# A change to a kernel

A Trainium2 kernel in raw Bass. Each change is traced through the code before it is run; then its result is given, and at the end why.

## The inputs

From the reference program:

~~~python
kernel_name = 'mk_macaron_d2_jaxref_r8_69f16f'
~~~

The reference program's inputs, by name, type and shape:

~~~text
L0_attn_x: float32 [16, 256, 128]
L0_attn_w_qkv: float32 [384, 128]
L0_attn_w_proj: float32 [128, 128]
L0_ffn_W_r: float32 [128, 128]
L0_ffn_W_k: float32 [128, 128]
L0_ffn_W_v: float32 [128, 128]
L0_ffn_mu_r: float32 [128]
L0_ffn_mu_k: float32 [128]
L1_attn_Wq: float32 [128, 128]
L1_attn_bq: float32 [128]
L1_attn_Wk: float32 [128, 128]
L1_attn_Wv: float32 [128, 128]
L1_attn_bv: float32 [128]
L1_attn_Wo: float32 [128, 128]
L1_attn_bo: float32 [128]
L1_attn_lna_w: float32 [128]
L1_attn_lnb_w: float32 [128]
L1_attn_lnc_w: float32 [8]
L1_attn_lnd_w: float32 [8]
L1_attn_lq_w: float32 [8, 8]
L1_attn_lq_b: float32 [8]
L1_attn_lk_w: float32 [8, 8]
L1_attn_lk_b: float32 [8]
L1_attn_lv_w: float32 [8, 8]
L1_attn_lv_b: float32 [8]
L1_attn_threshold: float32 []
L1_attn_temp_base: float32 []
L1_attn_factor: float32 []
L1_ffn_Wr: float32 [128, 8]
L1_ffn_br: float32 [8]
L1_ffn_W1: float32 [8, 128, 256]
L1_ffn_b1: float32 [8, 256]
L1_ffn_W2: float32 [8, 256, 128]
L1_ffn_b2: float32 [8, 128]
~~~

## The kernel

This version passes the check below. Parts that the changes do not touch are left out, as marked.

~~~python
from contextlib import ExitStack
import numpy as np
import concourse.bass as bass
from concourse import mybir
F32 = mybir.dt.float32
BF16 = mybir.dt.bfloat16
I32 = mybir.dt.int32
ALU = mybir.AluOpType
ACT = mybir.ActivationFunctionType
AX = mybir.AxisListType
P = 128
B, T, C = 16, 256, 128
H, HD = 16, 8
NT = T // P
# ... lines 15 to 17 left out
GT = GB * NT
NG = B // GB
# ... lines 20 to 25 stand in the diff
FIRST = NG - 2
ND = FIRST + AHEAD + 1
# ... lines 28 to 31 left out
QT = 4
QUADS = (SLOTS + QT - 1) // QT
MIN_SIZE, MAX_ITER = 64, 3
UP_WIN, DOWN_WIN, UP_DIFF, DOWN_DIFF = 1.1, 0.9, 0.05, 0.001
# ... lines 36 to 42 stand in the diff
SC = HD ** -0.25
INV_SQRT = HD ** -0.5
ROWS_QK = 9 * HD
ROW_WIN = ROWS_QK
ROW_MAX = ROWS_QK + 1
ROWS_P1 = ROWS_QK + 1
ROWS_P2 = ROW_MAX + 6
HP = H // 2
NGV = H // HG
PLANE = C * T
ROWS_T = 8 * HD
PARTS = (3, 3, 2)
W_Q0, W_K0, W_V0, W_P0, W_R, W_K, W_V, W_Q1, W_O1, W_K1, W_V1 = range(11)
def macaron_kernel(nc, a, out):
    ctx = ExitStack()
    with ctx:
        def sb(name, shape, dt=F32):
            return ctx.enter_context(nc.sbuf_tensor(name, shape, dt))
# ... lines 61 to 63 left out
        def head(hp, u):
            s, j = hp // 4, hp % 4
            return H // 2 + 2 * ((j + 2) % 4) + s if u else 2 * j + s
# ... lines 67 to 80 left out
        def sem(name):
            if name not in made:
                made[name] = ctx.enter_context(nc.semaphore(name))
            return made[name]
# ... lines 85 to 111 left out
        ident = sb("ident", [P, P])
        ident_b = sb("ident_b", [P, P], BF16)
# ... lines 114 to 119 stand in the diff
        pos_row = sb("pos_row", [P, T])
        pos_col = sb("pos_col", [P, NT])
# ... lines 122 to 131 left out
        mix = sb("mix", [P, 8, T])
        dy, xr, xk, er, rec, kr, ka, gated = [mix[:, i, :] for i in range(8)]
# ... lines 134 to 150 stand in the diff
        rstd_k = sb("rstd_k", [P, GT])
        qk32 = sb("qk32", [P, 2, T])
# ... lines 153 to 159 stand in the diff
        hln = sb("hln", [P, GT * H])
        hrs = sb("hrs", [P, GT * H])
# ... lines 162 to 172 left out
        s_sum = sb("s_sum", [P, NT, H])
        s_u = sb("s_u", [P, NT, H])
# ... lines 175 to 239 left out
        ahead_b = k_const[:, 0:P]
# ... lines 241 to 246 left out
        ps_q = pb("ps_q", [P, 2, 512])
        ps_k = pb("ps_k", [P, 2, 512])
        ps_o = pb("ps_o", [P, 2, 512])
# ... lines 250 to 255 stand in the diff
        scr_k = nc.dram_tensor("scr_k", (B, 3 * PLANE), BF16, kind="Internal").ap()
# ... lines 257 to 263 left out
        def on_all(src, dims):
            return bass.AP(src.tensor, 0, [[0, P]] + dims)
        def col(j):
            return cols[:, j:j + 1]
# ... lines 268 to 275 stand in the diff
            if isinstance(j, int):
# ... lines 277 to 300 left out
        def within(n, low, high):
            return not isinstance(n, int) or low <= n <= high
# ... lines 303 to 312 left out
        def mix2(b):
            return place(mix_order, 2, b, (2, 6))
# ... lines 315 to 385 left out
        def _(sp):
# ... lines 387 to 418 left out
            sp.wait_ge(sem("consts"), MASK_CONSTS)
# ... lines 420 to 428 left out
            def hold():
                sp.sem_inc(sem("held"), 1)
# ... lines 431 to 483 left out
            def fast_operands(f, b, p, half):
                sp.wait_ge(sem("fast_scores"), (f + B - 1) * HP)
# ... lines 486 to 529 left out
            sp.sem_inc(sem("fast_parts_out"), 32)
            sp.sem_inc(sem("K_out"), 48 * GB)
            sp.sem_inc(sem("parts_out"), 16)
            sp.sem_inc(sem("k_parts_out"), 48)
            def causal_operands(f, p, half):
# ... lines 535 to 540 left out
                if not isinstance(f, int) or f >= 2:
                    sp.wait_ge(sem("fast_scores"), (f - 1) * HP)
# ... lines 543 to 564 left out
            sp.wait_ge(sem("consts"), CONSTS + 7)
# ... lines 566 to 628 left out
        def _(pool):
            done = [0]
            def const(ins):
                ins.then_inc(sem("consts"), 1)
                done[0] += 1
                pool.wait_ge(sem("consts"), done[0])
            def select(t, op, fill, base, pattern, step):
                const(pool.affine_select(out=t, in_=t, compare_op=op, fill=fill, base=base, pattern=pattern,
                                         channel_multiplier=step))
            const(pool.memset(ident[:, :], 0.0))
            select(ident[:, :], ALU.not_equal, 1.0, 0, [[-1, P]], 1)
# ... lines 640 to 646 stand in the diff
            for t in (block_mask, tri):
                const(pool.memset(t[:, :, :], 1.0))
            for p in range(2):
                const(pool.memset(v_st[p][:, :, :, :], 0.0))
                const(pool.memset(v_heads(p)[:, :, :, HD:HD + 1], 1.0))
            select(ident_b[:, :], ALU.not_equal, 1.0, 0, [[-1, P]], 1)
            select(mask_q[:, :], ALU.is_ge, MASKED, 0, [[0, 2], [-1, P]], 1)
            select(mask_k[:, :], ALU.is_ge, MASKED, 0, [[0, 2], [1, P]], -1)
            for j in range(3):
                select(k_const[:, :], ALU.not_equal, 1.0, -(ROW_MAX + 2 * j), [[0, T]], 1)
                select(sel_l[:, :], ALU.not_equal, 1.0, -(ROW_MAX + 2 * j + 1), [[0, P]], 1)
            def masks():
                select(block_mask[:, :, :], ALU.is_ge, 0.0, 0, [[-HD, H], [0, HD]], 1)
                select(block_mask[:, :, :], ALU.is_ge, 0.0, HD - 1, [[HD, H], [0, HD]], -1)
                select(behind[:, :], ALU.is_gt, 0.0, 0, [[-1, P]], 1)
                select(tri[:, :, :], ALU.is_gt, 0.0, 0, [[1, EXP], [-1, EXP]], 0)
                const(pool.iota(pos_row[:, :], pattern=[[1, T]], base=0, channel_multiplier=0,
                                allow_small_or_imprecise_dtypes=True))
# ... lines 665 to 673 stand in the diff
            def mix_step(i, l):
# ... lines 675 to 682 left out
            def mix_add(i, b):
                pool.wait_ge(sem("F_gated"), i + 1)
# ... lines 685 to 723 left out
            def causal_keep(n, hp):
                g, j = hp * 2 // HG, hp * 2 % HG
                pool.wait_ge(sem("fast_exp"), n * HP + hp + 1 + 2)
# ... lines 727 to 731 left out
            def causal_round(n, p, half):
# ... lines 733 to 747 left out
                if second:
                    mix_step(mix2(n - 2), norm3(n - 2))
# ... lines 750 to 753 left out
                if second:
                    mix_square(mix2(n - 2))
                    mix_gate(mix2(n - 2))
# ... lines 757 to 760 left out
                if second:
                    mix_add(mix2(n - 2), n - 2)
            pool.sem_inc(sem("F_x"), 1)
            mix_step(mix1(0), norm1(0))
            masks()
            mix_square(mix1(0))
# ... lines 767 to 773 stand in the diff
            mix_step(mix1(2), norm1(2))
# ... lines 775 to 783 left out
            ffn(mix2(B - 2), norm3(B - 2), B - 2)
            ffn(mix2(B - 1), norm3(B - 1), B - 1)
# ... lines 786 to 882 left out
            def fast_focus():
                pool.sem_inc(sem("query_t"), 1)
                pool.sem_inc(sem("fast_q_new"), B)
# ... lines 886 to 930 left out
        def _(act):
# ... lines 932 to 935 left out
            def rsqrt(pre, n, per, var, tmp, res, scale=1.0):
                act.wait_ge(named(pre, "_mom"), (n * per + per) * (2 if per > 1 else 1))
                act.activation(tmp, var, ACT.Ln, scale=scale, bias=EPS).then_inc(named(pre, "_rstd"), 1)
                act.wait_ge(named(pre, "_rstd"), before(pre, "_rstd") + n * 2 + 1)
                act.activation(res, tmp, ACT.Exp, scale=-0.5).then_inc(named(pre, "_rstd"), 1)
            def token_norm(l, mv, lnv, rstd):
                rsqrt("T", l, NT, mv[:, 0:NT, 1], lnv[:, 0:NT], rstd[:, 0:NT])
            def ffn_tokens(i, l, bank):
# ... lines 944 to 946 left out
                copy(y_t[:, 1:T + 1], MIX_BANK[bank][:, 0:T]).then_inc(sem("T_ytc"), 1)
            def ffn_hidden(i, bank):
                act.wait_ge(sem("F_rk"), i + 1)
                if not isinstance(i, int) or i:
                    act.wait_ge(sem("F_gated"), i)
# ... lines 952 to 956 left out
                act.activation(er[:, :], er[:, :], ACT.Exp, scale=-1.0).then_inc(sem("F_ln"), 1)
                act.wait_ge(sem("F_ln"), i * 3 + 2)
                act.activation(er[:, :], er[:, :], ACT.Ln, bias=1.0).then_inc(sem("F_ln"), 1)
            def ffn_sigmoid(i):
                act.wait_ge(sem("F_sum"), i + 1)
                act.activation(rec[:, :], er[:, :], ACT.Exp, scale=-1.0).then_inc(sem("F_rec"), 1)
# ... lines 963 to 967 left out
            def split(n, s):
                act.wait_ge(sem("qk32"), (n + B) * 2 + 2)
                copy(parts[:, 0:s, 0, :], qk32[:, 0:s, :]).then_inc(sem("part_hi"), 1)
                act.wait_ge(sem("part_rest"), n + B + 1)
                copy(parts[:, 0:s, 1, :], rest[:, 0:s, :]).then_inc(sem("part_mid"), 1)
            def causal_front(n, l):
# ... lines 974 to 977 left out
                copy(qk32[:, 0, :], ps_m[:, 1, 0:T], INV_SQRT).then_inc(sem("qk32"), 1)
                copy(qk32[:, 1, :], ps_m[:, 1, T:2 * T]).then_inc(sem("qk32"), 1)
                split(n, 2)
            def focus_front(n, f):
# ... lines 982 to 986 left out
                copy(qk32[:, 0, :], ps_m[:, 0, 0:T]).then_inc(sem("qk32"), 2)
                split(n, 1)
            def maxima(n, causal):
                if causal:
                    act.wait_ge(sem("ml_m"), n + 1)
                    act.activation(ml[:, :, 1, :], ml[:, :, 0, :], ACT.Exp, bias=-CLIP).then_inc(sem("ml_l"), 1)
# ... lines 993 to 998 left out
            def exps(n, causal):
                w = 3 * P if causal else 2 * T
                for h in range(H):
# ... lines 1002 to 1005 left out
                    act.activation(e_buf[g % 2][:, h % HG, 0:w], ps_k[:, h % 2, 0:w], ACT.Exp)\
# ... lines 1007 to 1011 left out
            def evacuate(n, g):
                act.wait_ge(sem("values_done"), n * (H // HG) + g + 1 + 2)
                copy(o_sb[:, g, :], ps_o[:, g % 2, (g // 2) * T:(g // 2 + 1) * T]).then_inc(sem("o_evac"), 1)
# ... lines 1015 to 1017 left out
            def causal_parts(f):
                act.wait_ge(sem("G_qk"), f + 1)
                copy(qk32[:, 0, :], ps_m[:, 0, 0:T], INV_SQRT).then_inc(sem("qk32"), 1)
                copy(qk32[:, 1, :], ps_m[:, 0, T:2 * T]).then_inc(sem("qk32"), 1)
                act.wait_ge(sem("qk32"), f * 2 + 2)
# ... lines 1023 to 1030 stand in the diff
                    act.wait_ge(sem("fast_v"), f)
                copy(v_tok[:, :, :, :].rearrange("p t h d -> p (t h d)"), ps_m[:, 0, 0:T]).then_inc(sem("G_vc"), 1)
            def causal_exps(n, hp):
# ... lines 1034 to 1036 left out
                act.wait_ge(sem("fast_scores"), n * HP + hp + 1)
                act.activation(e_buf[g % 2][:, hp * 2 % HG:hp * 2 % HG + 2, 0:3 * P], ps_k[:, :, 0:3 * P],
                               ACT.Exp, bias=SHIFT).then_inc(sem("fast_exp"), 1)
            def evacuate_heads(n):
                act.wait_ge(sem("fast_values"), n * NGV + NGV + 2)
                act.wait_ge(sem("fast_o_t"), n + 1)
# ... lines 1043 to 1049 stand in the diff
            def causal_out(b):
                act.wait_ge(sem("A_ott"), b + 1)
                copy(o_t[:, :], ps_m[:, 1, 0:T]).then_inc(sem("A_otc"), 1)
            def causal_round(n, p, half):
                before, first, second, ahead = within(n, 1, B), within(n, 0, B - 4), within(n, 2, B), within(n, 0, B - 3)
                causal_exps(n, 0)
                if before:
                    evacuate_heads(n - 1)
                if first:
                    ffn_tokens(mix1(n + 3), norm1(n + 3), 0)
                if before:
                    max_exps(n - 1)
                causal_exps(n, 1)
                causal_exps(n, 2)
                if first:
                    ffn_hidden(mix1(n + 3), 0)
                causal_exps(n, 3)
                if second:
                    ffn_tokens(mix2(n - 2), norm3(n - 2), 1)
# ... lines 1069 to 1073 left out
                if isinstance(n, int) and n == B - 2:
# ... lines 1075 to 1080 left out
                if second:
                    ffn_hidden(mix2(n - 2), 1)
# ... lines 1083 to 1105 left out
            def mix_logits(m, pre="M"):
                act.wait_ge(named(pre, "_lmax"), before(pre, "_lmax") + turn(m) + 1)
                to = lexp_s[part((m - ND) // 2)][:, m % 2 * GT:m % 2 * GT + GT, :] if chosen(m) else lexp[:, 0:GT, :]
                act.activation(to, eq_[:, :, 0, :], ACT.Exp).then_inc(named(pre, "_lexp"), 1)
# ... lines 1110 to 1114 left out
            def hidden(m, e):
                act.wait_ge(sem("M_out"), m * EXP + tiles_past(m, QUADS) + e + 1)
                for f in range(NF):
                    j = e * NF + f
                    act.wait_ge(sem("M_h"), m * EXP * NF + tiles_past(m, SLOTS) + j + 1)
                    bank = (ps_q, ps_k)[j % 4 // 2][:, j % 2, :]
# ... lines 1121 to 1189 left out
            def pair_exps(n, hp):
# ... lines 1191 to 1193 left out
                act.wait_ge(sem("fast_scores"), (n + B) * HP + hp + 1)
                act.activation(e_buf[g % 2][:, hp * 2 % HG:hp * 2 % HG + 2, :], (ps_q, ps_k)[hp % 2][:, :, :],
                               ACT.Exp).then_inc(sem("fast_exp"), 1)
# ... lines 1197 to 1265 left out
            act.sem_inc(sem("exp_done"), 2)
            act.sem_inc(sem("M_relu"), 4)
            act.sem_inc(sem("fast_exp"), 2)
            act.sem_inc(sem("fast_evac"), 1)
            act.sem_inc(sem("G_vc"), 1)
# ... lines 1271 to 1299 left out
            act.activation(temps[:, Q_SC, :], temps[:, T_LN, :], ACT.Exp, scale=-0.5).then_inc(sem("setup_scalar"), 1)
# ... lines 1301 to 1385 left out
        def _(pe):
# ... lines 1387 to 1394 left out
            def ffn_hidden(i, bank):
                pe.wait_ge(sem("F_mix"), i * 2 + 2)
                bank = MIX_BANK[bank]
# ... lines 1398 to 1400 left out
                mm(bank[:, 0:T], w_t[:, W_K, :], xk[:, :], start=True, stop=True).then_inc(sem("F_rk"), 1)
# ... lines 1402 to 1412 left out
            def causal_front(n, l):
# ... lines 1414 to 1417 left out
                for t in range(NT):
                    last = mm(ps_o[:, 0, t * P:(t + 1) * P], z_t[:, t * P:(t + 1) * P], w_t[:, W_V0, :],
# ... lines 1420 to 1425 left out
            def values_front(f):
                pe.wait_ge(sem("qk32"), f * 2 + 2)
                for t in range(NT):
# ... lines 1429 to 1455 stand in the diff
                for u in range(2):
                    h, o = head(hp, u), ps_k[:, u, :]
                    mm(o[:, 0:P], k[0:ROWS_P1, h, P:2 * P], q[0:ROWS_P1, h, P:2 * P], start=True, stop=True)
                    last = mm(o[:, P:3 * P], k[0:ROWS_P1, h, 0:P], q[0:ROWS_P1, h, :], start=True, stop=True)
                last.then_inc(sem("fast_scores"), 1)
            def causal_values(n, p, g):
                pe.wait_ge(sem("causal_kept"), n * HP + (g + 1) * HG // 2)
# ... lines 1463 to 1465 left out
                for kt in range(NT):
                    for j in range(HG):
                        h = in_group(g, j)
                        at, low = VW * column_tile(h), h // (H // 2) * T
                        if kt:
                            last = mm(ps_o[at:at + VW, 0, low + P:low + T], v_st[p][:, kt, h, :], e_buf[g % 2][:, j, 0:P],
                                      start=False, stop=True, tile_position=(0, at), skip_group_check=True)
                        else:
                            last = mm(ps_o[at:at + VW, 0, low:low + T], v_st[p][:, kt, h, :],
                                      e_buf[g % 2][:, j, P:3 * P], start=g == 0, stop=False, tile_position=(0, at),
                                      skip_group_check=True)
                last.then_inc(sem("fast_values"), 1)
            def sums_t():
                for t in range(NT):
# ... lines 1480 to 1492 stand in the diff
                    last = tr(ps_m[:, 1, t * P:(t + 1) * P], o_tok[:, t, :, :].rearrange("p h d -> p (h d)"))
# ... lines 1494 to 1500 left out
            def value_sums(n, p):
                if not isinstance(n, int) or n >= 1:
# ... lines 1503 to 1509 left out
            def causal_round(n, p, half):
                before, first, second, ahead = within(n, 1, B), within(n, 0, B - 4), within(n, 2, B), within(n, 0, B - 3)
                b = n - 1
                for hp in range(HP):
                    row_scores(n, p, half, hp)
                    causal_scores(n, p, hp)
# ... lines 1516 to 1523 stand in the diff
                    elif hp == 1:
                        if isinstance(n, int) and n == B - 1:
# ... lines 1526 to 1528 left out
                    elif hp == 2:
                        if first:
                            ffn_hidden(mix1(n + 3), 0)
# ... lines 1532 to 1540 stand in the diff
                            ffn_out(mix1(n + 3), 0)
                    elif hp == 4:
# ... lines 1543 to 1545 left out
                    elif hp == 5:
                        if before:
                            causal_project(b)
                        if ahead:
                            if first:
                                pe.wait_ge(sem("F_gated"), mix1(n + 3) + 1)
# ... lines 1552 to 1554 left out
                        if second:
                            ffn_hidden(mix2(n - 2), 1)
                    elif hp == 6:
# ... lines 1558 to 1583 left out
            def maxima_scores(n, p, causal):
                pe.wait_ge(sem("operands_in"), n * 64 + 64)
                q, k = q_st[p], k_st[p]
                for h in range(H):
                    pe.wait_ge(sem("max_done"), n * H + h + 1)
                    o = ps_q[:, h % 2, :]
                    if causal:
                        mm(o[:, P:3 * P], ident_b[:, :], mask_q[:, :], start=True, stop=False, skip_group_check=True)
                        mm(o[:, 0:2 * P], q[0:ROWS_P1, h, P:2 * P], k[0:ROWS_P1, h, :], start=False, stop=False,
                           skip_group_check=True)
# ... lines 1594 to 1608 left out
            def products(n, p, causal):
# ... lines 1610 to 1633 left out
                for h in range(H):
                    pe.wait_ge(sem("exp_done"), n * H + h + 1)
                    o = ps_k[:, h % 2, :]
                    if causal:
                        mm(o[:, 0:2 * P], ident_b[:, :], mask_k[:, :], start=True, stop=False, skip_group_check=True)
                        mm(o[:, 0:P], k[0:ROWS_P2, h, P:2 * P], q[0:ROWS_P2, h, P:2 * P], start=False, stop=False,
                           skip_group_check=True)
                        last = mm(o[:, P:3 * P], k[0:ROWS_P2, h, 0:P], q[0:ROWS_P2, h, :], start=False, stop=True,
                                  skip_group_check=True)
# ... lines 1643 to 1704 left out
            def hidden(m, u, e):
                for f in range(NF):
                    j = e * NF + f
                    pe.wait_ge(sem("M_relu"), m * EXP * NF + tiles_past(m, SLOTS) + j + 1)
                    bank = (ps_q, ps_k)[j % 4 // 2][:, j % 2, :]
# ... lines 1710 to 1727 left out
            def key_product(g, w, free, at):
                pe.wait_ge(sem(free), at)
# ... lines 1730 to 1836 left out
            def pair_scores(n, p, half, hp):
                pe.wait_ge(sem("fast_exp"), (n + B) * HP + hp + 1)
                if hp == 0:
                    pe.wait_ge(sem(f"fast_operands_in_{p}"), half * 128 + 128 - B // 2 * 64)
                bank = (ps_q, ps_k)[hp % 2]
                for t in range(NT):
                    for u in range(2):
                        at, h = slice(64 * u, 64 * u + ROWS_T), head(hp, u) % HP
                        last = mm(bank[:, u, t * T:(t + 1) * T], k_st[p][at, h, t * P:(t + 1) * P], q_st[p][at, h, :],
                                  start=True, stop=True, tile_position=(64 * u, 0))
                last.then_inc(sem("fast_scores"), 1)
            def fast_values(n, p, g):
                pe.wait_ge(sem("fast_exp"), (n + B) * HP + (g + 1) * HG // 2 + 2)
# ... lines 1850 to 1852 left out
                for kt in range(NT):
                    for j in range(HG):
                        h = in_group(g, j)
                        at, low = VW * column_tile(h), h // (H // 2) * T
                        last = mm(ps_o[at:at + VW, p, low:low + T], v_st[p][:, kt, h, :],
                                  e_buf[g % 2][:, j, kt * T:(kt + 1) * T], start=g == 0 and kt == 0, stop=kt == NT - 1,
                                  tile_position=(0, at), skip_group_check=True)
                last.then_inc(sem("fast_values"), 1)
            def back_tokens(n, b, it):
                pe.wait_ge(sem("fast_evac"), n + B + 1 + 1)
# ... lines 1863 to 1869 stand in the diff
                    last = tr(ps_m[:, 1, t * P:(t + 1) * P], o_tok[:, t, :, :].rearrange("p h d -> p (h d)"))
# ... lines 1871 to 1877 left out
            def change_sum(it, bank):
                pe.wait_ge(sem("d_total"), it + 1)
                mm(ps_m[:, bank, 0:1], ones[:, :], dtot[:, :], start=True, stop=True).then_inc(sem("d_sum"), 1)
            def fast_focus():
                last_group(lambda g, u: mixture(g, u, 0, True, True, more=lambda g, e: ahead(0, g, e)))
                for it in range(MAX_ITER):
                    final = it == MAX_ITER - 1
                    def body(n, b, p, half):
                        first = isinstance(b, int) and b == 0
# ... lines 1887 to 1992 left out
            pe.sem_inc(sem("operands_free"), 2)
            pe.sem_inc(sem("values_done"), 2)
            pe.sem_inc(sem("M_out"), 2)
            pe.sem_inc(sem("fast_values"), 2)
# ... lines 1997 to 2004 left out
            pe.wait_ge(sem("F_gated"), mix1(0) + 1)
            tokens_t("T", norm1(2), y, MIX_BANK[2], NT)
# ... lines 2007 to 2013 stand in the diff
            pe.wait_ge(sem("setup_vector"), 1)
# ... lines 2015 to 2018 left out
            tokens_t("T", norm2(1), y, ps_m[:, 0, :], NT)
# ... lines 2020 to 2026 stand in the diff
                .then_inc(sem("setup_tensor"), 1)
            mm(ps_q[:, 1, 0:P], bv_rep[:, :], block_w[:, 2, :], start=True, stop=True)\
                .then_inc(sem("setup_tensor"), 1)
            pe.wait_ge(sem("setup_scalar"), 5)
            pe.wait_ge(sem("F_gated"), mix1(2) + 1)
            causal_steps(pe, causal_round)
            causal_values(B - 1, 1, NGV - 1)
            pe.wait_ge(sem("F_gated"), mix2(B - 3) + 1)
            tokens_t("T", norm3(B - 2), y_b, MIX_BANK[1], NT)
            causal_back(B - 1)
            ffn_hidden(mix2(B - 2), 1)
            ffn_out(mix2(B - 2), 1)
# ... lines 2039 to 2041 left out
            mm(ps_m[:, 0, 0:1], ones[:, :], safe[:, 0:1], start=True, stop=True).then_inc(sem("setup_tensor"), 1)
            pe.wait_ge(sem("F_gated"), mix2(B - 2) + 1)
# ... lines 2044 to 2095 left out
            def tile_out(c, i, e):
                j, r, k, t = c * SLOTS + i, order_in(c) * SLOTS + i, c * QUADS + i // QT, i % QT
                if t == 0:
                    own = order_in(c) * QUADS + i // QT
                    pe.wait_ge(sem("M_comb"), past("M_comb", c, part(c) * QUADS + max(own - 1, 0)))
# ... lines 2101 to 2108 left out
            def ahead(k, g, e):
# ... lines 2110 to 2118 left out
                if (g, e) == (1, 1):
                    pe.wait_ge(sem("consts"), CONSTS + 8)
# ... lines 2121 to 2134 left out
            def tiles(k):
                first = CHUNKS[k][0]
                pe.wait_ge(sem("D_slots"), first * 2 + 1)
                at = []
# ... lines 2139 to 2168 left out
        def _(dve):
            tt, ts, stt, red = dve.tensor_tensor, dve.tensor_scalar, dve.scalar_tensor_tensor, dve.tensor_reduce
# ... lines 2171 to 2181 left out
            def hold():
                dve.sem_inc(sem("held"), 1)
# ... lines 2184 to 2202 left out
            def mix_inputs(i):
                dve.wait_ge(sem("F_dy"), i + 1)
                stt(xr[:, :], dy[:, :], col(MU_R), y_t[:, 0:T], ALU.mult, ALU.add).then_inc(sem("F_mix"), 1)
                stt(xk[:, :], dy[:, :], col(MU_K), y_t[:, 0:T], ALU.mult, ALU.add).then_inc(sem("F_mix"), 1)
            def mix_gated(i, bank):
# ... lines 2208 to 2210 left out
                stt(gated[:, :], MIX_BANK[bank][:, 0:T], 0.5, rec[:, :], ALU.mult, ALU.mult).then_inc(sem("F_gated"), 1)
# ... lines 2212 to 2217 left out
            def causal_front(n, l, p, b):
                hold()
                layernorm("T", l, of_x(b), of(y), NT)
                dve.wait_ge(sem("G_v"), n + B + 1)
# ... lines 2222 to 2247 stand in the diff
                dve.wait_ge(sem("v_sums_c"), b + 1)
                dve.wait_ge(sem("fast_o_t"), b + 1 + 1)
                hold()
                tt(s_sum[:, :, :], BACK_HEADS[:, :, :, HD], low_behind[:, :].unsqueeze(2).broadcast_to([P, NT, H]), ALU.add)
                stt(o_tok[:, :, :, :], vs[:, 0:NT, :, :], LOW, BACK_HEADS[:, :, :, 0:HD], ALU.mult, ALU.add)\
# ... lines 2253 to 2261 stand in the diff
                s(stt(s_den[:, :, :], s_u[:, :, :], P_EPS * T, s_sum[:, :, :], ALU.mult, ALU.add))
# ... lines 2263 to 2297 left out
            def causal_round(n, p, half):
                before, first, second, ahead = within(n, 1, B), within(n, 0, B - 4), within(n, 2, B), within(n, 0, B - 3)
                b = n - 1
# ... lines 2301 to 2308 stand in the diff
                    mix_stats(0, 0)
# ... lines 2310 to 2313 left out
                row_maxima(n, 2)
# ... lines 2315 to 2318 left out
                row_maxima(n, 3)
                if before:
                    causal_normalise(b)
                if isinstance(n, int) and n == B - 2:
                    mix_norm(0, 0, "M", y2)
                row_maxima(n, 4)
                if isinstance(n, int) and n == B - 1:
# ... lines 2326 to 2416 left out
            def mix_ranks(m, pre="M"):
# ... lines 2418 to 2439 left out
                own = part((m - ND) // 2)
# ... lines 2441 to 2499 left out
            def key_keys(g):
# ... lines 2501 to 2507 left out
                red(hvar[:, :], heads(sqr, GT), AX.X, ALU.add).then_inc(sem("K_mom"), 1)
# ... lines 2509 to 2613 left out
            def query_deviations(f, src):
# ... lines 2615 to 2620 left out
                red(hvar[:, 0:NT * H], heads(sqr, NT), AX.X, ALU.add).then_inc(sem("query_mom"), 1)
# ... lines 2622 to 2636 left out
            def focus_back(n, f, b, it):
# ... lines 2638 to 2652 left out
                if it == 0:
                    hold()
                    red(dsum[:, bass.ds(b, 1)], ot, AX.X, ALU.add, apply_absolute_value=True).then_inc(sem("d_part"), 1)
# ... lines 2656 to 2667 left out
                else:
                    ts(o_prev[:, :], heads_out[:, b, :], c1(DONE), None, ALU.mult).then_inc(sem("d_diff"), 1)
                    dve.wait_ge(sem("d_diff"), B * 2 + b + 1)
                    stt(ot, ot, c1(KEEP), o_prev[:, :], ALU.mult, ALU.add).then_inc(sem("O_o"), 1)
# ... lines 2672 to 2692 left out
            def evacuate_heads(n, p):
                dve.wait_ge(sem("fast_values"), (n + B) * NGV + NGV + 2)
                dve.wait_ge(sem("fast_o_t"), n + B + 1)
                hold()
                dve.tensor_copy(o_sb[:, 0:2, :], ps_o[:, p, :].rearrange("p (r t) -> p r t", r=2)).then_inc(sem("fast_evac"), 1)
            def normalise(n, it):
                dve.wait_ge(sem("fast_q_new"), n + B if it < MAX_ITER - 1 else (MAX_ITER - 1) * B + B)
                dve.wait_ge(sem("fast_o_t"), n + B + 1 + 1)
                hold()
                dve.reciprocal(s_rec[:, :, :], BACK_HEADS[:, :, :, HD]).then_inc(sem("focus_norm"), 1)
# ... lines 2703 to 2709 left out
            def change(n, b, it):
# ... lines 2711 to 2722 left out
                else:
                    ts(o_prev[:, :], heads_out[:, b, :], c1(DONE), None, ALU.mult).then_inc(sem("d_diff"), 1)
                    dve.wait_ge(sem("d_diff"), B + b + 1)
                    stt(ot, ot, c1(KEEP), o_prev[:, :], ALU.mult, ALU.add).then_inc(sem("O_o"), 1)
# ... lines 2727 to 2733 left out
            def fast_focus():
                dve.sem_inc(sem("fast_hi"), 1)
                dve.sem_inc(sem("O_x"), 1)
# ... lines 2737 to 2839 left out
            def link(ins):
                ins.then_inc(sem("control"), 1)
                step_at[0] += 1
                dve.wait_ge(sem("control"), step_at[0])
# ... lines 2844 to 2896 left out
            dve.sem_inc(sem("max_done"), 2)
            dve.sem_inc(sem("clamp_done"), 2)
            dve.sem_inc(sem("K_hi"), 1)
            dve.sem_inc(sem("M_comb"), 2)
            dve.sem_inc(sem("o_evac"), 2)
# ... lines 2902 to 2917 left out
            dve.wait_ge(sem("consts"), MASK_CONSTS)
# ... lines 2919 to 2924 left out
            dve.wait_ge(sem("F_rk"), mix1(1) + 1)
# ... lines 2926 to 2932 stand in the diff
            for j in range(3):
# ... lines 2934 to 2937 left out
            for row in (block_w[:, 0, :], block_w[:, 1, :], rows[:, R_LQ, :], rows[:, R_LK, :]):
                per = row.rearrange("p (h d) -> p h d", h=H)
                link(red(hvar[:, 0:H], per, AX.X, ALU.add))
                link(stt(per, hvar[:, 0:H].unsqueeze(2).broadcast_to([P, H, HD]), -1.0 / HD, per, ALU.mult, ALU.add))
# ... lines 2942 to 2954 stand in the diff
            back_normed(B - 2)
            mix_inputs(mix2(B - 2))
# ... lines 2957 to 2959 left out
            mix_gated(mix2(B - 2), 1)
            link(red(safe[:, 1:2], top[:, :], AX.X, ALU.max))
            link(ts(safe[:, 0:1], safe[:, 1:2], MAX_SAFE, None, ALU.is_le))
            link(tt(corr2[:, :, :].rearrange("p h d -> p (h d)"), w_t[:, W_V0, :], w_t[:, W_V0, :], ALU.mult))
# ... lines 2964 to 2973 stand in the diff
            dve.wait_ge(sem("setup_tensor"), 8)
            link(ts(c1(T0), ps_m[:, 0, 0:1], float(P) - 0.5, None, ALU.is_lt))
# ... lines 2976 to 2978 left out
            mix_inputs(mix2(B - 1))
            mix_gated(mix2(B - 1), 1)
# ... lines 2981 to 2997 left out
            def tile_experts(c):
                s = Steps("M_step", STEP_AT["tile", c], 9)
                w, own = CT * EXP, part(c)
# ... lines 3001 to 3026 left out
                ts(expert[c], owner[own], float(EXP - 1), None, ALU.min).then_inc(sem("D_slots"), 1)
                s.end()
            def slot_numbers(c):
                s = Steps("M_step", STEP_AT["slot", c], 6)
                at, lane, tile = slot_i[part(c)]
# ... lines 3032 to 3043 left out
            def slot_weights(c):
                s = Steps("M_step", STEP_AT["weight", c], 6)
                own, share = part(c), weigh[part(c)]
# ... lines 3047 to 3091 left out
            def ahead(k, g, e):
# ... lines 3093 to 3104 left out
                if (g, e) == (1, 1):
                    dve.wait_ge(sem("consts"), CONSTS + 8)
# ... lines 3107 to 3195 left out
~~~

## The check

Each version is built for the chip and then run in the instruction-level simulator with its race detector on. The run must end, and the outputs must be finite and agree with the reference within bounds. A version can fail by a data race, a semaphore race, a deadlock, NaN or inf, wrong values, a read of memory that it has not written, or a refusal by the build. The simulator fills memory that was never written with NaN and refuses most reads of bytes that still belong to an earlier tile.

## Change 1, to the kernel above

~~~diff
--- before.py
+++ after.py
@@ -20,6 +20,8 @@
 HG = 4
 VW = 32
 OW = VW // 2
+RH = P // 2
+SEGS = 5
 CB = 4
 CT = CB * NT
 AHEAD = 3
@@ -36,7 +38,7 @@
 EPS = 1e-5
 CLIP, DEN_EPS, P_EPS = 100.0, 1e-6, 1e-8
 MASKED = -1.0e30
-MAX_SAFE, CLIP_SAFE, V_SAFE = 55.0, 80.0, 60.0
+MAX_SAFE, V_SAFE = 55.0, 60.0
 SHIFT = 18.0
 LOW = float(np.exp(np.float64(SHIFT - CLIP)))
 SAFE = 60.0
@@ -114,6 +116,7 @@
         ones = sb("ones", [P, P])
         ones_b = sb("ones_b", [P, T], BF16)
         mask_q = sb("mask_q", [P, 2 * P], BF16)
+        mask_d = sb("mask_d", [P, 2, RH], BF16)
         mask_k = sb("mask_k", [P, 2 * P], BF16)
         sel_l = sb("sel_l", [P, P], BF16)
         k_const = sb("k_const", [P, T], BF16)
@@ -134,17 +137,15 @@
         z_t = sb("z_t", [P, GT * P])
         v_tok = sb("v_tok", [P, NT, H, HD])
         vs = sb("vs", [P, 3, H, HD])
-        mx = sb("mx", [P, H, 3])
-        rmax = sb("rmax", [P, NT, H])
-        emax = sb("emax", [P, NT, H])
+        mx = sb("mx", [P, HP, 2, SEGS])
+        rmax = sb("rmax", [P, NT, 2, HP])
+        emax = sb("emax", [P, NT, 2, HP])
         low_behind = sb("low_behind", [P, NT])
-        qk_max = sb("qk_max", [H, B, 2])
-        qk_bound = sb("qk_bound", [H, B])
         top = sb("top", [P, B])
+        bottom = sb("bottom", [P, B])
         safe = sb("safe", [P, 4])
         redo = sb("redo", [P, 1], I32)
         behind = sb("behind", [P, P])
-        head_sum = sb("head_sum", [P, H], BF16)
         st_k = sb("st_k", [P, GT, 6])
         mv_k = sb("mv_k", [P, GT, 2])
         lnv_k = sb("lnv_k", [P, GT])
@@ -153,7 +154,6 @@
         rest = sb("rest", [P, 2, T])
         parts = sb("parts", [P, 2, 3, T], BF16)
         cen = sb("cen", [P, GT, H, HD])
-        squares = sb("squares", [P, 2 * T], BF16)
         sqr = sb("sqr", [P, GT, H, HD])
         nrm = sb("nrm", [P, GT, HD, H])
         hvar = sb("hvar", [P, GT * H])
@@ -250,6 +250,7 @@
         ps_m = pb("ps_m", [P, 2, 512])
         MIX_BANK = [ps_m[:, 0, :], ps_o[:, 1, :], ps_k[:, 1, :], ps_o[:, 0, :]]
         SQUARES = [ps_m[:, 1, :], ps_k[:, 1, :], ps_o[:, 0, :]]
+        HALVES = (((3, 4), ((0, 3), (4, 0))), ((1, 4), ((0, 1), (2, 2))))
         BACK = ps_m[:, 1, :]
         BACK_HEADS = BACK.rearrange("p (t h w) -> p t h w", t=NT, w=OW)
         scr_q = nc.dram_tensor("scr_q", (2, 3, PLANE), BF16, kind="Internal").ap()
@@ -268,8 +269,8 @@
         def c1(j):
             return ctl[:, j:j + 1]
         LOTS = {}
-        CONSTS = 42
-        MASK_CONSTS = CONSTS - HD
+        CONSTS = 37
+        MASK_CONSTS = CONSTS - 4
         FIRST_CONSTS = 3
         LAST = MAX_ITER * B
         def follow(n, j, by):
@@ -640,7 +641,7 @@
             const(pool.memset(y_t[:, 0:1], 0.0))
             assert done[0] == FIRST_CONSTS
             const(pool.memset(blank, 0.0))
-            for t in (ident_b, mask_q, mask_k, sel_l, k_const, head_sum):
+            for t in (ident_b, mask_q, mask_k, sel_l, k_const):
                 const(pool.memset(t[:, :], 0.0))
             for t in (ones, ones_b, behind):
                 const(pool.memset(t[:, :], 1.0))
@@ -665,9 +666,11 @@
                 const(pool.iota(pos_col[:, :], pattern=[[P, NT]], base=0, channel_multiplier=1,
                                 allow_small_or_imprecise_dtypes=True))
                 assert done[0] == MASK_CONSTS
-            def head_sums():
-                for d in range(HD):
-                    select(head_sum[:, :], ALU.not_equal, 1.0, -d * H, [[-1, H]], 1)
+            def half_masks():
+                for u in range(2):
+                    at = slice(u * RH, u * RH + RH)
+                    for i in range(2):
+                        const(pool.tensor_copy(mask_d[at, i, :], mask_q[at, at]))
                 assert done[0] == CONSTS
             def hold():
                 pool.sem_inc(sem("held"), 1)
@@ -767,7 +770,7 @@
             mix_gate(mix1(0))
             mix_step(mix1(1), norm1(1))
             mix_add(mix1(0), 0)
-            head_sums()
+            half_masks()
             mix_square(mix1(1))
             mix_gate(mix1(1))
             causal_parts(0)
@@ -1023,8 +1026,6 @@
                 act.wait_ge(sem("parts_out"), f * 16 + 16)
                 act.wait_ge(sem("k_parts_out"), f * 48 + 48)
                 copy(parts[:, :, 0, :], qk32[:, :, :]).then_inc(sem("part_hi"), 1)
-                act.activation(squares[:, :], qk32[:, :, :].rearrange("p s t -> p (s t)"), ACT.Square)\
-                    .then_inc(sem("qk_squares"), 1)
             def causal_values(f):
                 act.wait_ge(sem("G_v"), f + 1)
                 if not isinstance(f, int) or f >= 1:
@@ -1043,7 +1044,7 @@
                 copy(o_sb[:, 0:2, :], ps_o[:, 0, :].rearrange("p (r t) -> p r t", r=2)).then_inc(sem("fast_evac"), 1)
             def max_exps(n):
                 act.wait_ge(sem("row_maxima"), n + 1)
-                act.activation(emax[:, :, :], rmax[:, :, :], ACT.Exp, bias=SHIFT).then_inc(sem("max_exps"), 1)
+                act.activation(emax[:, :, :, :], rmax[:, :, :, :], ACT.Exp, bias=SHIFT).then_inc(sem("max_exps"), 1)
             def value_sums(n):
                 act.wait_ge(sem("v_sums"), n + 1)
                 copy(vs[:, :, :, :].rearrange("p s h d -> p (s h d)"), ps_m[:, 1, 0:3 * P]).then_inc(sem("v_sums_c"), 1)
@@ -1429,27 +1430,22 @@
                     last = mm(ps_m[:, 0, t * P:(t + 1) * P], z_t[:, t * P:(t + 1) * P], w_t[:, W_V0, :],
                               start=True, stop=True)
                 last.then_inc(sem("G_v"), 1)
-            def squared_lengths(f):
-                pe.wait_ge(sem("qk_squares"), f + 1)
-                if isinstance(f, int) and f in (1, 2):
-                    pe.wait_ge(sem("qk_longest"), f)
-                elif not isinstance(f, int) or f >= 4:
-                    pe.wait_ge(sem("F_gated"), mix2(f - 4) + 1)
-                elif f == 3:
-                    pe.wait_ge(sem("qk_longest"), f)
-                mm(ps_o[0:H, 1, :], head_sum[:, :], squares[:, :], start=True, stop=True).then_inc(sem("qk_lengths"), 1)
             def row_scores(n, p, half, hp):
                 if hp == 0:
                     pe.wait_ge(sem(f"fast_operands_in_{p}"), half * 64 + 64)
                 q, k = q_st[p], k_st[p]
-                for u in range(2):
-                    h, o = head(hp, u), ps_q[:, u, :]
-                    pe.wait_ge(sem("row_max"), n * H + hp * 2 + u + 1)
-                    mm(o[:, P:3 * P], ident_b[:, :], mask_q[:, :], start=True, stop=False, skip_group_check=True)
-                    mm(o[:, 0:2 * P], q[0:ROWS_P1, h, P:2 * P], k[0:ROWS_P1, h, :], start=False, stop=False,
+                pe.wait_ge(sem("row_max"), n * HP + hp + 1)
+                for bank, (own, rows_of) in enumerate(HALVES):
+                    o = ps_q[:, bank, 0:SEGS * RH].rearrange("p (s k) -> p s k", k=RH)
+                    mm(o[:, own[0]:own[1] + 1:own[1] - own[0], :], ident_b[:, :], mask_d[:, :, :], start=True, stop=False,
                        skip_group_check=True)
-                    mm(o[:, 2 * P:3 * P], q[0:ROWS_P1, h, 0:P], k[0:ROWS_P1, h, 0:P], start=False,
-                       stop=True, skip_group_check=True).then_inc(sem("row_scores"), 1)
+                    for at, j in rows_of:
+                        for u in range(2):
+                            h = hp + u * HP
+                            last = mm(ps_q[u * RH:u * RH + RH, bank, at * RH:(at + j + 1) * RH],
+                                      q[0:ROWS_P1, h, j * RH:(j + 1) * RH], k[0:ROWS_P1, h, 0:(j + 1) * RH],
+                                      start=False, stop=True, tile_position=(0, u * RH), skip_group_check=True)
+                last.then_inc(sem("row_scores"), 1)
             def causal_scores(n, p, hp):
                 pe.wait_ge(sem("fast_exp"), n * HP + hp + 2)
                 q, k = q_st[p], k_st[p]
@@ -1480,13 +1476,21 @@
                     for r in range(2):
                         i = t * 2 + r
                         last = tr(BACK[:, i * P:(i + 1) * P], o_sb[:, r, t * P:(t + 1) * P])
-                last.then_inc(sem("fast_o_t"), 1)
+                return last
             def causal_back(b):
                 pe.wait_ge(sem("fast_evac"), b + 1 + 1)
                 if not isinstance(b, int) or b >= 1:
                     pe.wait_ge(sem("v_sums_c"), b + 1)
                 pe.wait_ge(sem("fast_o_read"), b + 1)
                 sums_t()
+                pe.wait_ge(sem("max_exps"), b + 1)
+                for s in range(2):
+                    for u in range(2):
+                        at = slice(u * RH, u * RH + RH)
+                        last = mm(BACK_HEADS[s * RH:s * RH + RH, :, u * HP:(u + 1) * HP, HD + 1], ident[at, at],
+                                  emax[at, :, s, :], start=False, stop=True, tile_position=(u * RH, s * RH),
+                                  skip_group_check=True)
+                last.then_inc(sem("fast_o_t"), 1)
             def causal_out(b):
                 pe.wait_ge(sem("A_o"), b + 1)
                 for t in range(NT):
@@ -1516,8 +1520,6 @@
                     if hp == 0:
                         if before:
                             causal_values(b, 1 - p, NGV - 1)
-                        if within(n, 1, B - 2):
-                            squared_lengths(n + 1)
                         if first:
                             pe.wait_ge(sem("G_vc"), n + 2 + 1 if ahead else B)
                             tokens_t("T", norm1(n + 3), y, ps_m[:, 0, :], NT)
@@ -1532,9 +1534,7 @@
                         causal_values(n, p, 0)
                     elif hp == 3:
                         if second:
-                            if within(n, 0, B - 2):
-                                pe.wait_ge(sem("qk_longest"), n + 2)
-                            else:
+                            if within(n, 3, B):
                                 pe.wait_ge(sem("F_gated"), mix2(n - 3) + 1)
                             tokens_t("T", norm3(n - 2), y_b, MIX_BANK[1], NT)
                         if first:
@@ -1863,7 +1863,7 @@
                 if it == MAX_ITER - 1:
                     pe.wait_ge(sem("O_x"), b + 1)
                 pe.wait_ge(sem("fast_o_read"), n + B + 1)
-                sums_t()
+                sums_t().then_inc(sem("fast_o_t"), 1)
             def back_out(b):
                 pe.wait_ge(sem("O_o"), b + 1)
                 for t in range(NT):
@@ -2007,7 +2007,6 @@
             values_front(0)
             ffn_out(mix1(1), 3)
             pe.wait_ge(sem("consts"), CONSTS)
-            squared_lengths(0)
             ffn_hidden(mix1(2), 2)
             pe.wait_ge(sem("vectors_in_max_out"), LOTS["vectors_in_max_out"])
             tr(ps_m[:, 1, 256:256 + EXP * NF], b1_nat[:, :], EXP * NF).then_inc(sem("setup_tensor"), 1)
@@ -2020,7 +2019,6 @@
             ffn_out(mix1(2), 2)
             queries_keys(1)
             values_front(1)
-            squared_lengths(1)
             pe.wait_ge(sem("setup_vector"), 2)
             mm(ps_q[:, 0, 0:P], w_nat[:, 9, :], block_w[:, 1, :], start=True, stop=True)
             mm(ps_q[:, 0, P:2 * P], w_nat[:, 10, :], block_w[:, 2, :], start=True, stop=True)\
@@ -2222,26 +2220,22 @@
                 dve.tensor_copy(v_heads(p)[:, :, :, 0:HD],
                                 ps_o[:, 0, 0:T].rearrange("p (a s d) -> p a s d", s=2, d=HD))\
                     .then_inc(sem("values_ready"), 1)
-            def longest(f):
-                dve.wait_ge(sem("qk_lengths"), f + 1)
-                hold()
-                red(qk_max[:, f, :], ps_o[0:H, 1, :].rearrange("p (s t) -> p s t", s=2), AX.X, ALU.max)\
-                    .then_inc(sem("qk_longest"), 1)
             def row_maxima(n, hp):
                 if hp == 0 and (not isinstance(n, int) or n >= 1):
                     dve.wait_ge(sem("row_maxima"), n)
-                for u in range(2):
-                    h = head(hp, u)
-                    dve.wait_ge(sem("row_scores"), n * H + hp * 2 + u + 1)
-                    hold()
-                    red(mx[:, h, :], ps_q[:, u, 0:3 * P].rearrange("p (c k) -> p c k", c=3), AX.X, ALU.max)\
-                        .then_inc(sem("row_max"), 1)
+                dve.wait_ge(sem("row_scores"), n * HP + hp + 1)
+                hold()
+                red(mx[:, hp, :, :], ps_q[:, :, 0:SEGS * RH].rearrange("p b (s k) -> p b s k", k=RH), AX.X, ALU.max)\
+                    .then_inc(sem("row_max"), 1)
             def all_maxima(n):
-                dve.wait_ge(sem("row_max"), n * H + H + 2)
-                hold()
-                tt(rmax[:, 1, :], mx[:, :, 0], mx[:, :, 1], ALU.max)
-                red(top[:, bass.ds(n, 1)], mx[:, :, :].rearrange("p h c -> p (h c)"), AX.X, ALU.max)
-                dve.tensor_copy(rmax[:, 0, :], mx[:, :, 2]).then_inc(sem("row_maxima"), 1)
+                dve.wait_ge(sem("row_max"), n * HP + HP + 1)
+                hold()
+                for bank, (own, rows_of) in enumerate(HALVES):
+                    for at, j in rows_of:
+                        if j:
+                            red(rmax[:, j // 2, j % 2, :], mx[:, :, bank, at:at + j + 1], AX.X, ALU.max)
+                red(top[:, bass.ds(n, 1)], mx[:, :, :, :].rearrange("p h b c -> p (h b c)"), AX.X, ALU.max)
+                dve.tensor_copy(rmax[:, 0, 0, :], mx[:, :, 0, SEGS - 1]).then_inc(sem("row_maxima"), 1)
             def causal_sums(b):
                 if within(b, 1, B):
                     dve.wait_ge(sem("A_ott"), b)
@@ -2253,9 +2247,10 @@
                     .then_inc(sem("fast_o_read"), 1)
             def causal_weights(b):
                 s = Steps("A_step", b * 6, 3)
-                dve.wait_ge(sem("max_exps"), b + 1)
+                dve.wait_ge(sem("row_maxima"), b + 1)
                 dve.wait_ge(sem("fast_o_read"), b + 1 + 1)
-                s(stt(s_u[:, :, :], emax[:, :, :], DEN_EPS, s_sum[:, :, :], ALU.mult, ALU.add))
+                red(bottom[:, bass.ds(b, 1)], rmax[:, :, :, :].rearrange("p t s h -> p (t s h)"), AX.X, ALU.min)
+                s(stt(s_u[:, :, :], BACK_HEADS[:, :, :, HD + 1], DEN_EPS, s_sum[:, :, :], ALU.mult, ALU.add))
                 s.wait()
                 hold()
                 s(ts(s_du[:, :, :], s_u[:, :, :], P_EPS, None, ALU.mult))
@@ -2301,8 +2296,6 @@
                 row_maxima(n, 0)
                 if second:
                     back_normed(n - 2)
-                if within(n, 1, B - 2):
-                    longest(n + 1)
                 row_maxima(n, 1)
                 if within(n, B - 2, B - 2) and isinstance(n, int):
                     dve.wait_ge(sem("F_x"), mix2(GB - 1) + 1 + 1)
@@ -2926,7 +2919,6 @@
             mix_inputs(mix1(2))
             middle_norm(1)
             middle_normed(1, norm1(2))
-            longest(0)
             link(dve.tensor_copy(rows[:, R_LQ:R_LND + 1, :].rearrange("p j (h d) -> p j h d", h=H),
                                  per_head[:, :, :].unsqueeze(2).broadcast_to([P, 5, H, HD])))
             dve.wait_ge(sem("setup_tensor"), 5)
@@ -2942,13 +2934,12 @@
             link(ts(rows[:, R_BQ, :], rows[:, R_BQ, :], SC, None, ALU.mult))
             link(ts(bv_rep[:, :], ones[:, :], col(BV), None, ALU.mult))
             dve.nop().then_inc(sem("setup_vector"), 1)
-            longest(1)
             dve.wait_ge(sem("setup_tensor"), 7)
             link(tt(v_bias[:, :], ps_q[:, 1, 0:P], rows[:, R_LV, :], ALU.add))
             link(dve.memset(c1(CW), float(max(min(T, 256), MIN_SIZE))))
             temperatures()
             link(ts(low_behind[:, :], pos_col[:, :], -LOW, LOW * (T - 1), ALU.mult, ALU.add))
-            dve.sem_inc(sem("row_max"), 2)
+            dve.sem_inc(sem("row_max"), 1)
             dve.sem_inc(sem("fast_o_t"), 1)
             dve.sem_inc(sem("fast_o_read"), 1)
             causal_steps(dve, causal_round)
@@ -2964,10 +2955,9 @@
             link(red(safe[:, 2:3], corr2[:, :, :].rearrange("p h d -> p (h d)"), AX.X, ALU.add))
             link(ts(safe[:, 3:4], safe[:, 2:3], V_SAFE, None, ALU.is_le))
             link(tt(safe[:, 0:1], safe[:, 0:1], safe[:, 3:4], ALU.mult))
-            link(tt(qk_bound[:, :], qk_max[:, :, 0], qk_max[:, :, 1], ALU.mult))
-            link(red(safe[0:H, 1:2], qk_bound[:, :], AX.X, ALU.max))
-            link(ts(safe[0:H, 2:3], safe[0:H, 1:2], CLIP_SAFE * CLIP_SAFE * (1.0 - 2.0 ** -6), None, ALU.is_le))
-            link(tt(safe[0:H, 0:1], safe[0:H, 0:1], safe[0:H, 2:3], ALU.mult))
+            link(red(safe[:, 1:2], bottom[:, :], AX.X, ALU.min))
+            link(ts(safe[:, 2:3], safe[:, 1:2], -MAX_SAFE, None, ALU.is_ge))
+            link(tt(safe[:, 0:1], safe[:, 0:1], safe[:, 2:3], ALU.mult))
             dve.nop().then_inc(sem("setup_vector"), 1)
             causal_add(B - 1)
             back_norm(B - 1)
~~~

### Trace

1. Hunks in order.
   - Constants: `RH = 64`, `SEGS = 5`; `CLIP_SAFE` goes.
   - SBUF: `mask_d` (256 bytes per partition) and `bottom` come; `qk_max`, `qk_bound`, `head_sum`, `squares` go; `mx`, `rmax`, `emax` change shape.
   - `HALVES`; `CONSTS` 42 to 37, `MASK_CONSTS` to `CONSTS - 4`.
   - Pool: the `head_sum` memset goes; `half_masks` replaces `head_sums`.
   - ACT: the Square and its `qk_squares` go; `max_exps` becomes 4-D.
   - PE: `squared_lengths` goes; `row_scores` is rewritten on both `ps_q` banks; `sums_t` returns its last instruction; `causal_back` gains a `max_exps` wait and four matmuls into `BACK_HEADS`; the hp 3 wait changes; `back_tokens` takes the increment.
   - DVE: `longest` goes; `row_maxima`, `all_maxima`, `causal_weights`, the `row_max` seed and the safety test change.

2. Does the constant count hold? The old 42 loses one memset and eight selects and gains four copies: 37. `MASK_CONSTS` was 34, loses the memset, and is 33 = 37 - 4. `mask_d[at, i, :]` copies `mask_q[at, at]`, a finished select; each `const` waits for its own completion. PE runs `pe.wait_ge(sem("consts"), CONSTS)` before any round, so `mask_d` is written before its first read. GpSimd touches SBUF only. Closed. SBUF shrinks: `squares` alone gave back 1024 bytes.

3. Are all `ps_q` columns written before the reduce? Bank 0: j=3 at segments 0..3, j=0 at segment 4. Bank 1: j=1 at 0..1, j=2 at 2..4. That is 320 columns in each bank, on partitions 0-63 for u=0 and 64-127 for u=1. Diagonals are segments 3, 4 and 1, 4. The `own` slices `3:5:1` and `1:5:3` name exactly these, each [128, 2, 64] like `mask_d`. The mask matmul starts, clearing the whole bank's bits on all quadrants; row matmuls then add on the diagonals and overwrite elsewhere. The u products use row tile 0 for both and column tiles 0 and 64. The Trainium skill's PSUM page lets different column tiles use disjoint partitions of one bank at once. No fault here.

4. Semaphores of that loop. DVE seeds `row_max` with 1. PE at (0,0) needs 1; at (0,1) needs 2, given by `row_maxima(0,0)`; at (1,0) needs 9 = 1 + 8; at (15,7) needs 128. `row_scores` rises once per hp, and DVE waits `n * HP + hp + 1`. `all_maxima(0)` waits 9, the eighth reduce. Counts and lag agree with the old buffering, where each bank also waited for its previous reduce.

5. Maxima layout. `mx[:, hp, :, :]` is [128, 2, 5] from [128, 2, 5, 64]: three free dimensions. `all_maxima`: j=3 reduces segments 0:4 of bank 0 into `rmax[:, 1, 1, :]`; j=1 reduces 0:2 of bank 1 into `[0, 1]`; j=2 reduces 2:5 into `[1, 0]`; the copy of segment 4 of bank 0 fills `[0, 0]`. All four slots are written. `mx` is not overwritten early, since hp 0 waits `row_maxima` n.

6. Is `rmax` or `emax` overwritten while read? The old DVE wait on `max_exps` is gone. Now PE waits `max_exps` b+1, `last.then_inc(sem("fast_o_t"), 1)` follows the emax matmuls, and `causal_sums` waits `fast_o_t` b+2 before DVE can reach `all_maxima(b+1)`. ACT rewrites `emax` only after that. The chain holds for b = 0, a middle b and, where printed, 15.

7. Can PE's new wait deadlock? ACT runs `max_exps(n-1)` after `evacuate_heads(n-1)`, which `causal_back` already needed, and `ffn_tokens`, whose transposes PE issues at hp 0. The call place of `causal_back` inside the rounds and ACT's tail are left out, so round 15's tail cannot be checked fully. No cycle appears in the printed lines.

8. What does column HD+1 hold when the emax matmul arrives? `v_st` is zeroed, then filled at 0:HD and HD only, so the transposed column 9 is zero. A set bit gives 0 + emax and a clear bit gives emax: equal. Indices: output partition `s*64+m`, head `u*8+hp`, tile t receives `emax[u*64+m, t, s, hp]`, token `t*128+s*64+m`. Values are right.

9. Is the late read of `BACK_HEADS[:, :, :, HD + 1]` safe after `fast_o_read` was raised? `causal_out(b)` waits `A_o`, which follows the weights on DVE; `causal_back(b+1)` waits `max_exps` b+2, behind `all_maxima(b+1)`. The wait inside `value_sums` is left out. The stt has one PSUM input, which is legal.

10. The four matmuls against each other: `tile_position=(u * RH, s * RH)`, u innermost. For s=0 the first uses row tile 0 (rows 0-63) and the second row tile 64, both writing `ps_m` bank 1, partitions 0-63, 16 fp32 columns each, with no wait between. The Trainium skill's PSUM page says different row tiles may not access one bank at the same time, that software must order them, and that two such writes into one bank and quadrant raise a collision from 4 fp32 columns up. Queue order is no cover: its TensorE page has matmuls on distinct row groups overlapping, about 4 ns apart. The same pair recurs at s=1, in every `causal_back`. By contrast `pair_scores` sends u=0 and u=1 to `bank[:, u, ...]`, different banks. This one stays open as a bank conflict.

11. Removed waits. At hp 3 the `qk_longest` wait becomes `F_gated` of `mix2(n-3)` under `within(n, 3, B)`, guarding `ps_o[:, 1, :]`. For n = 2 the printed earlier writer, `squared_lengths`, is gone. No printed wait on `qk_squares`, `qk_lengths` or `qk_longest` survives.

12. Safety test: `bottom` is written for every b by `causal_weights` and reduced after the last. `safe[:, 0:1]` now uses all 128 rows, matching the sum against P - 0.5. Values stay finite where row maxima are moderate.

13. Weighing: counts, shapes, values and reuse close on printed lines. The only fault met is step 10, two row tiles into one bank unordered, first met in the first `causal_back`. Whether the simulator's detector looks between two TensorE writes is the main doubt. The forecast is a PSUM bank conflict.

Verdict before the run: it fails with a data race (chance of passing: 45 in 100).

### Result

The version failed with a data race.

~~~text
PsumBankConflict: PSUM bank conflict (core 0): PE WRITE(ps_m) and the earlier PE WRITE(ps_m) both use PSUM bank 7, partitions 0-31, and nothing orders them: the earlier instruction is PE instruction #246 and engine PE is only synchronized with PE instructions through #227. PSUM collision: two Tensor Engine matmuls from different row tiles (stationary operands at SBUF partitions 0 and 64, tiling mode 64x64) write the same PSUM bank quadrant (partitions 0-63 and 0-63) without ordering. The PE array runs different row tiles of one tiling mode concurrently; on trn2 this is NRT error 1004 (PSUM_COLLISION) at 4 or more fp32 columns per matmul and silently wrong sums at 1-2 columns.
Prior Instruction I-9350 :  PE Matmult wait:S[max_exps]>=1 out=[dt.float32@ps_m_set+521:[[1024, 64], [256, 2], [16, 8]]] in=[dt.float32@emax_set:[[32, 64], [16, 2], [1, 8]], dt.float32@ident_set:[[128, 64], [1, 64]]] start_tensor_calc=False stop_tensor_calc=True tile_size=(64, 64) tile_position=(0, 0) 
Current Instruction I-9351 :  PE Matmult out=[dt.float32@ps_m_set+649:[[1024, 64], [256, 2], [16, 8]]] in=[dt.float32@emax_set+2048:[[32, 64], [16, 2], [1, 8]], dt.float32@ident_set+8256:[[128, 64], [1, 64]]] start_tensor_calc=False stop_tensor_calc=True tile_size=(64, 64) tile_position=(64, 0) 
~~~

## Trying a fix

Step 10 found this. I-9350 and I-9351 are u = 0 and u = 1 at s = 0: `emax` partitions 0 and 64, mode 64x64, `ps_m` bank 7, PE #246 against #227. Contracting over all partitions with `ident[:, at]` leaves one row tile.

~~~diff
--- before.py
+++ after.py
@@ -1488,6 +1488,6 @@
                     for u in range(2):
                         at = slice(u * RH, u * RH + RH)
-                        last = mm(BACK_HEADS[s * RH:s * RH + RH, :, u * HP:(u + 1) * HP, HD + 1], ident[at, at],
-                                  emax[at, :, s, :], start=False, stop=True, tile_position=(u * RH, s * RH),
+                        last = mm(BACK_HEADS[s * RH:s * RH + RH, :, u * HP:(u + 1) * HP, HD + 1], ident[:, at],
+                                  emax[:, :, s, :], start=False, stop=True, tile_position=(0, s * RH),
                                   skip_group_check=True)
                 last.then_inc(sem("fast_o_t"), 1)
~~~

All four products now use row tile 0; the two column tiles write disjoint partitions. `ident[:, at]` still selects `emax[u * 64 + m]`, and the added terms are zero while `emax` is finite, as maxima up to 55 plus 18 leave it. Counts and space stay. The main risk is a fault hidden until now: the late read of column `HD + 1` after `fast_o_read`, against a left-out PE write to that bank. A pass is likelier. Chance of passing: 78 in 100.

The patched version passed the check.

The run confirms that one row tile for all four products removes the conflict; the patched version was not run on a chip. The patch cures the fault: both `u` products now pass through the same rows in queue order. It keeps the rest of the change. The forecast's risk from a PE write after `fast_o_read` was a guess at left-out lines, and no fault was reported there.

## Why change 1 failed

The rule is in the Trainium skill's PSUM page: matmuls from different row tiles may not use one PSUM bank at the same time, and software must order them. Before the change `causal_back` wrote `BACK` only by the transposes of `sums_t()`, and DVE read `emax` straight from SBUF, so `causal_back` brought no pair of row tiles into that bank.

A chip would be harmed: each matmul writes 2 × 8 = 16 fp32 columns, above the 4 at which that page measured error 1004. Not run on a chip.

The trace in hindsight. The forecast before the first run was right, by the real cause, and step 10 decided it.

One ground of step 9 does not hold: `pe.wait_ge(sem("max_exps"), b + 1)` stands after `sums_t()`, which already rewrites `BACK`, so that wait does not guard the late read of column `HD + 1`. The `A_o` wait of `causal_out(b)`, the other ground given, is left. The patched version keeps this order, and no fault was reported there. Recounted, and holding: 42 - 1 - 8 + 4 = 37; 33 = 37 - 4; 15 * 8 + 7 + 1 = 128 for `row_max`; 5 × 64 = 320 columns per bank.

The result settles the doubt in step 13: the detector does compare two TensorE writes. Steps 7, 9 and 11 leaned on left-out lines (the call place of `causal_back` inside the rounds, the wait in `value_sums`, other users of `ps_o[:, 1, :]`). The failing run stopped too early to judge them. The patched version leaves all three places unchanged and passed.

To carry over. When a change adds matmuls with a `tile_position`, list row tile, tiling mode, bank and partitions for each pair of matmuls that nothing orders: different row tiles of one tiling mode writing one bank and quadrant need an order between them, and queue order does not give it. Contracting over all rows with a column slice of the identity keeps one row tile, provided that the added rows are written and finite.
